# Gated cross-attention block followed by a top-two routed expert feed-forward

A Trainium2 kernel in raw Bass, and a series of changes to it. Each change is traced through the code, then its result is given.

Each engine runs its own instruction stream inside one block, and named semaphores carry every dependency between them. The tensor engine transposes the context into PSUM banks in seven groups; the scalar engine copies each group out as a high part and the vector engine subtracts to get the low part, so that three float32r products stand for one float32 product. Weight products, key biases and the KQ and VO matrices are prepared once, with the banks `S`, `T`, `A` and `B` reused from phase to phase. Tiles of 128 rows of `X` then pass through softmax attention, the gated residual, normalization, routing to two experts and the gated feed-forward. Finished tiles are stored by the sync engine after `s_final`.

## The inputs

The reference program's inputs, by name, type and shape:

~~~text
x: float32 [1, 2048, 256]
ctx_1024: float32 [1, 1601, 256]
g_xattn: float32 [1]
g_ffn: float32 [1]
L0_xattn_Wq: float32 [256, 256]
L0_xattn_bq: float32 [256]
L0_xattn_Wk: float32 [256, 256]
L0_xattn_bk: float32 [256]
L0_xattn_Wv: float32 [256, 256]
L0_xattn_bv: float32 [256]
L0_xattn_Wo: float32 [256, 256]
L0_xattn_bo: float32 [256]
L0_ffn_Wg: float32 [8, 256]
L0_ffn_bg: float32 [8]
L0_ffn_W1: float32 [8, 64, 256]
L0_ffn_W2: float32 [8, 256, 64]
~~~

## The kernel

This version passes the check below. Parts that the changes do not touch are left out, as marked.

~~~python
from contextlib import ExitStack
import concourse.bass as bass
from concourse import mybir
ALU = mybir.AluOpType
ACT = mybir.ActivationFunctionType
AX_X = mybir.AxisListType.X
F32 = mybir.dt.float32
F32R = mybir.dt.float32r
U32 = mybir.dt.uint32
P = 128
EPS = 1e-5
LORA_SCALING = 2.0
def flamingo_layer(nc, x, ctx_1024, g_xattn, g_ffn, Wq, bq, Wk, bk, Wv, bv, Wo, bo, Wg, bg, W1, W2, out):
    SQ, D = x.shape[1], x.shape[2]
    KEYS = ctx_1024.shape[1]
    E, R, _ = W1.shape
    TILES = SQ // P
    DC = D // P
    FULL = KEYS // P
    REST = KEYS - FULL * P
    KT = FULL + 1
    KPAD = KEYS + KEYS % 2
    CH = 402
    CHUNKS = [(c * CH, min(CH, KPAD - c * CH)) for c in range(4)]
    GROUPS = [range(g * 4, min(g * 4 + 4, KT)) for g in range(4)]
    HALF = 2 * CH
    ER = E * R
    ET = ER // P
    UPW = ER // 2 + E // 2
    SCALE = float(D) ** -0.5
    WARM_UP = 7
    assert D == 2 * P and REST > 0 and CHUNKS[-1][0] + CHUNKS[-1][1] == KPAD and ER == 512
    assert TILES % 2 == 0 and TILES >= 8
    with ExitStack() as ctx:
        def sb(name, shape, dt=F32):
            return ctx.enter_context(nc.sbuf_tensor(name, shape, dt))
        def bank(name):
            return ctx.enter_context(nc.psum_tensor(name, [P, 512], F32))
        def sem(name):
            return ctx.enter_context(nc.semaphore(name))
        X = sb("X", [P, TILES * D])
        ident = sb("ident", [P, P])
        ctx_nat = sb("ctx_nat", [P, KT, D])
        ctxT_hi = sb("ctxT_hi", [P, DC, KPAD], F32R)
        ctxT_lo = sb("ctxT_lo", [P, DC, KPAD], F32R)
        wq = sb("wq", [P, DC, D + 1])
        wk = sb("wk", [P, DC, D])
        wv = sb("wv", [P, DC, D])
        wo = sb("wo", [P, DC, D])
        woT = sb("woT", [P, DC, D])
        woT_hi = sb("woT_hi", [P, DC, D], F32R)
        woT_lo = sb("woT_lo", [P, DC, D], F32R)
        wkq_hi = sb("wkq_hi", [P, DC, D], F32R)
        wkq_lo = sb("wkq_lo", [P, DC, D], F32R)
        wvo_hi = sb("wvo_hi", [P, DC, D], F32R)
        wvo_lo = sb("wvo_lo", [P, DC, D], F32R)
        KQ_hi = sb("KQ_hi", [P, DC, KPAD], F32R)
        KQ_lo = sb("KQ_lo", [P, DC, KPAD], F32R)
# ... lines 59 to 67 left out
        ones_row = sb("ones_row", [1, P])
        small = sb("small", [P, 5])
        bqwk_row = sb("bqwk_row", [P, D])
        bqwk_used = sb("bqwk_used", [P, 2, D])
        kb_col = sb("kb_col", [P, KT])
# ... lines 73 to 110 left out
        w2T_lo = sb("w2T_lo", [P, ET, D], F32R)
        ctx_flat = ctx_nat[:].rearrange("p n d -> p (n d)")
        hid = ctx_flat[:, 0:2 * ER].rearrange("p (b e r) -> p b e r", b=2, e=E)
        zb = ctx_flat[:, 2 * ER:2 * ER + 2 * D].rearrange("p (b d) -> p b d", b=2)
        def reuse(w):
            flat, b = w[:].rearrange("p a k -> p (a k)"), 2 * ER
            return (flat[:, 0:b].rearrange("p (b a n) -> p b a n", b=2, a=ET),
                    flat[:, b:b + 2 * D].rearrange("p (b a n) -> p b a n", b=2, a=DC))
        hT_hi, zT_hi = reuse(ctxT_hi)
# ... lines 120 to 126 left out
        expert_no = sb("expert_no", [P, E])
        half_signs = sb("half_signs", [P, 2])
        halves = sb("halves", [P, 2])
        is_top = sb("is_top", [P, 2, 2, E])
        gate_two = sb("gate_two", [P, 2, 2, E])
        expert_gate = sb("expert_gate", [P, 2, E])
        S = [bank(f"S{c}") for c in range(4)]
        T = [bank(f"T{c}") for c in range(2)]
        A = bank("A")
        B = bank("B")
        ld = {n: sem("ld_" + n) for n in ("wkq", "bq", "bk", "ctx0", "ctx1", "ctx2", "wo", "wv", "bvo", "gates",
                                          "x0", "x1", "w1", "w2", "wg")}
        s_ident0 = sem("ident_zero"); s_ident = sem("ident_ready")
        s_const = sem("constants_ready")
        s_gate = sem("gate_tanh_ready"); s_fscale = sem("ffn_scale_ready")
        s_wide = sem("wide_biases_ready")
        s_wkq_mm = sem("wkq_product"); s_wkq_hi = sem("wkq_hi_ready"); s_wkq_lo = sem("wkq_lo_ready")
        s_small_mm = sem("small_products"); s_small = sem("small_ready")
        s_bqwk_mm = sem("bqwk_transposed"); s_bqwk = sem("bqwk_row_ready"); s_kbcol = sem("key_bias_column_ready")
        s_cT = sem("ctx_transposed"); s_cT_hi = sem("ctxT_hi_ready"); s_cT_lo = sem("ctxT_lo_ready")
        s_pad = sem("ctxT_pad_zero")
        s_kq_mm = sem("KQ_product"); s_kq_hi = sem("KQ_hi_ready"); s_kq_lo = sem("KQ_lo_ready")
        s_kb_mm = sem("key_bias_transposed"); s_kb = sem("key_bias_ready")
        s_woT_mm = sem("wo_transposed"); s_woT = sem("woT_ready"); s_woT_hi = sem("woT_hi_ready")
        s_woT_lo = sem("woT_lo_ready")
        s_wvo_mm = sem("wvo_product"); s_wvo_hi = sem("wvo_hi_ready"); s_wvo_lo = sem("wvo_lo_ready")
        s_vb_mm = sem("vo_bias_product"); s_vb = sem("vo_bias_ready")
        s_vo_mm = sem("VO_product"); s_vo_sum = sem("VO_sum_ready"); s_vo_hi = sem("VO_hi_ready")
        s_vo_lo = sem("VO_lo_ready")
        s_xbn = sem("x_bn_ready"); s_xmv = sem("x_mv_ready"); s_xve = sem("x_ve_ready")
        s_xpow = sem("x_rstd_ready"); s_xsh = sem("x_shift_ready")
# ... lines 158 to 176 left out
        s_gelu = sem("gelu_ready"); s_gated = sem("hidden_gated"); s_gated2 = sem("second_half_gated")
        s_hT = sem("hidden_transposed"); s_hT_hi = sem("hT_hi_ready"); s_hT_lo = sem("hT_lo_ready")
        s_down = sem("down_product"); s_final = sem("final_ready"); s_out = sem("out_stored")
        def f32(ap):
            return ap.bitcast(F32)
        def count(eng, value):
            return value if isinstance(value, int) else eng.compute_val(value)
        def tile_of(t):
            return X[:, bass.ds(t * D, D)]
        def projected(last):
            return (S[3] if last else A)[:, D:2 * D]
        def VO_bank(n):
            return (A, T[0], T[1])[n % 3]
        def key_rows(n):
            return P if n < FULL else REST
        def ctxT_part(dst, g):
            n = 2 * P if g < 6 else REST
            return (dst[:, :, g * 2 * P:g * 2 * P + n],
                    S[g % 4][:].rearrange("p (a k) -> p a k", a=2)[:, :, 0:n])
        def pT_part(dst, g):
            tiles = GROUPS[g]
            rows = key_rows(tiles[-1])
            n = len(tiles)
            return (rows, dst[0:rows, tiles[0]:tiles[0] + n, :].rearrange("p a d -> p (a d)"),
                    T[g % 2][0:rows, 0:n * P])
        def gated_half(t, h):
            half = slice(h * E // 2, (h + 1) * E // 2)
            units = hid[:, t % 2, half]
            return units, units, expert_gate[:, t % 2, half].unsqueeze(2).to_broadcast([P, E // 2, R])
        def wgT_part():
            return B[:, 0:DC * E].rearrange("p (a b n) -> p a b n", a=DC, b=2)
        block = ctx.enter_context(nc.Block())
        x_rows = x[0].rearrange("(p t) d -> p (t d)", t=TILES)
        out_rows = out[0].rearrange("(p t) d -> p (t d)", t=TILES)
        def column(v):
            return v.rearrange("(a p) -> p a", p=P)
        def row(v):
            return v.rearrange("(a d) -> a d", a=1)
        @block.sync
        def _(sp):
            full = ctx_1024[0, 0:FULL * P, :].rearrange("(p n) d -> p n d", n=FULL)
            third = FULL // 3
            for n in range(0, third, 2):
                sp.dma_start(ctx_nat[:, n:n + 2, :], full[:, n:n + 2, :]).then_inc(ld["ctx0"], 16)
            sp.dma_start(wk[:], Wk.rearrange("(a p) d -> p a d", p=P)).then_inc(ld["wkq"], 16)
            sp.dma_start(wq[:, :, 0:D], Wq.rearrange("(a p) d -> p a d", p=P)).then_inc(ld["wkq"], 16)
            sp.dma_start(ctx_nat[:, third:2 * third, :], full[:, third:2 * third, :]).then_inc(ld["ctx1"], 16)
            sp.dma_start(ctx_nat[:, 2 * third:FULL, :], full[:, 2 * third:FULL, :]).then_inc(ld["ctx2"], 16)
            sp.dma_start(ctx_nat[0:REST, FULL, :], ctx_1024[0, FULL * P:KEYS, :]).then_inc(ld["ctx2"], 16)
            sp.dma_start(wo[:], Wo.rearrange("(a p) d -> p a d", p=P)).then_inc(ld["wo"], 16)
            sp.dma_start(wv[:], Wv.rearrange("(a p) d -> p a d", p=P)).then_inc(ld["wv"], 16)
            n = TILES // 2 * D
            with nc.allow_non_contiguous_dma(reason="short vectors"):
                sp.dma_start(bv_col[:], column(bv)).then_inc(ld["bvo"], 16)
                sp.dma_start(bo_row[:], row(bo)).then_inc(ld["bvo"], 16)
                sp.dma_start(X[:, 0:n], x_rows[:, 0:n]).then_inc(ld["x0"], 16)
                for i, g in enumerate((g_xattn, g_ffn)):
                    sp.dma_start(gates[:, i:i + 1], row(g).to_broadcast([P, 1])).then_inc(ld["gates"], 16)
                sp.dma_start(X[:, n:2 * n], x_rows[:, n:2 * n]).then_inc(ld["x1"], 16)
                sp.dma_start(wg[:], Wg).then_inc(ld["wg"], 16)
                sp.dma_start(bg_wide[:], row(bg).to_broadcast([P, E])).then_inc(ld["wg"], 16)
            sp.dma_start(w1[:], W1.rearrange("e r d -> (e r) d").rearrange("(a p) d -> p a d", p=P)
                         ).then_inc(ld["w1"], 16)
            for dc in range(DC):
                sp.dma_start(w2[:, dc, :, :], W2[:, dc * P:(dc + 1) * P, :].rearrange("e p r -> p e r")
                             ).then_inc(ld["w2"], 16)
            for t in range(0, TILES - 2, 2):
                sp.wait_ge(s_final, t + 2)
                sp.dma_start(out_rows[:, t * D:(t + 2) * D], X[:, t * D:(t + 2) * D]).then_inc(s_out, 16)
            for t in range(TILES - 2, TILES):
                sp.wait_ge(s_final, t + 1)
                sp.dma_start(out_rows[:, t * D:(t + 1) * D], X[:, t * D:(t + 1) * D]).then_inc(s_out, 16)
            sp.wait_ge(s_out, 16 * (TILES // 2 + 1))
        @block.gpsimd
        def _(pool):
            pool.memset(ident[:], 0.0).then_inc(s_ident0, 1)
            pool.wait_ge(s_ident0, 1)
            pool.affine_select(out=ident[:], in_=ident[:], compare_op=ALU.not_equal, fill=1.0, base=0,
                               pattern=[[-1, P]], channel_multiplier=1).then_inc(s_ident, 1)
            pool.memset(minus_half[:], -0.5).then_inc(s_const, 1)
# ... lines 257 to 277 left out
            def vo_low(n):
                k = key_rows(n)
                pool.wait_ge(s_vo_hi, n + 1)
                pool.tensor_tensor(VO_lo[0:k, n, :], VO_sum[0:k, n % 3, :], f32(VO_hi[0:k, n, :]),
                                   ALU.subtract).then_inc(s_vo_lo, 1)
# ... lines 283 to 288 left out
            def keep_z(t, par):
                pool.wait_ge(s_const, E + 5)
                pool.wait_ge(s_zmv, t + 1)
                pool.tensor_copy(z_all[:, bass.ds(t * 2, 2)], z_mv[:, par, :]).then_inc(s_zall, 1)
# ... lines 293 to 298 left out
            def z_moments(t0, t1):
                batch = 1 if t0 == 0 else 2
                mean, var = (z_all[:].rearrange("p (t k) -> p t k", k=2)[:, t0:t1, k] for k in (0, 1))
                pool.wait_ge(s_zall, t1)
# ... lines 303 to 315 left out
            def gate_hidden(t, par):
                pool.wait_ge(s_gelu, t + 1)
                pool.wait_ge(s_eg, t + 1)
                pool.tensor_tensor(hid[:, par], hid[:, par],
                                   expert_gate[:, par, :].unsqueeze(2).to_broadcast([P, E, R]),
                                   ALU.mult).then_inc(s_gated, 1)
            gate_hidden(0, 0)
# ... lines 323 to 328 left out
                gate_hidden(t, 0)
                gate_hidden(t + 1, 1)
            for t in range(TILES - 2, TILES):
                pool.wait_ge(s_gelu, t + 1)
                pool.wait_ge(s_eg, t + 1)
                pool.tensor_tensor(*gated_half(t, 0), ALU.mult).then_inc(s_gated, 1)
        @block.tensor
        def _(pe):
            def three(dst, lhs_hi, lhs_lo, rhs_hi, rhs_lo, first, last):
                pe.matmul(dst, lhs_hi, rhs_hi, start=first, stop=False)
                pe.matmul(dst, lhs_hi, rhs_lo, start=False, stop=False)
                return pe.matmul(dst, lhs_lo, rhs_hi, start=False, stop=last)
            def transpose_ctx(g):
                piece, count_of = ((("ctx0", 32),) * 2 + (("ctx1", 16),) * 2 + (("ctx2", 32),) * 3)[g]
                pe.wait_ge(ld[piece], count_of)
                if g >= 4:
                    pe.wait_ge(s_cT_lo, g - 3)
                for jc in range(DC):
                    for n in [n for n in (2 * g, 2 * g + 1) if n < KT]:
                        k = key_rows(n)
                        at = jc * 2 * P + (n - 2 * g) * P
                        mm = pe.transpose(S[g % 4][:, at:at + k], ctx_nat[0:k, n, jc * P:(jc + 1) * P],
                                          ident[0:k, 0:k])
                mm.then_inc(s_cT, 1)
            pe.wait_ge(s_ident, 1)
            for _ in range(WARM_UP):
                pe.matmul(B[:, 0:P], ident[:], ident[:], start=True, stop=True)
            transpose_ctx(0)
            transpose_ctx(1)
            pe.wait_ge(ld["wkq"], 32)
            pe.wait_ge(ld["bq"], 16)
            for jc in range(DC):
                for cc in range(DC):
                    mm = pe.matmul(T[jc][:, 0:D + 1], wk[:, cc, jc * P:(jc + 1) * P], wq[:, cc, :],
                                   start=(cc == 0), stop=(cc == DC - 1))
                mm.then_inc(s_wkq_mm, 1)
            for g in range(2, 7):
                transpose_ctx(g)
            pe.wait_ge(ld["bk"], 16)
            pe.wait_ge(s_wide, 1)
            for i in range(DC + 1):
                for cc in range(DC):
                    w = wq[:, cc, i * P:(i + 1) * P] if i < DC else bq_wide[:, cc, :]
                    mm = pe.matmul(A[:, i:i + 1], w, bk_col[:, cc:cc + 1], start=(cc == 0), stop=(cc == DC - 1))
            mm.then_inc(s_small_mm, 1)
            pe.wait_ge(s_small, 2)
            for jc in range(DC):
                mm = pe.transpose(B[:, jc * P:(jc + 1) * P], small[:, 3 + jc:4 + jc].to_broadcast([P, P]), ident[:])
            mm.then_inc(s_bqwk_mm, 1)
            pe.wait_ge(ld["wo"], 16)
            pe.wait_ge(s_wkq_lo, 2)
            pe.wait_ge(s_small, 2)
            for cc in range(DC):
                for oc in range(DC):
                    mm = pe.transpose(T[0][:, cc * D + oc * P:cc * D + (oc + 1) * P],
                                      wo[:, oc, cc * P:(cc + 1) * P], ident[:])
            mm.then_inc(s_woT_mm, 1)
            pe.wait_ge(s_wkq_hi, 2)
            pe.wait_ge(s_cT_hi, 7)
            pe.wait_ge(s_cT_lo, 7)
            pe.wait_ge(s_pad, 2)
            for u in range(DC * 4):
                fc, (k0, kn) = u // 4, CHUNKS[u % 4]
                if u >= 4:
                    pe.wait_ge(s_kq_lo, u - 3)
                for jc in range(DC):
                    mm = three(S[u % 4][:, 0:kn], wkq_hi[:, jc, fc * P:(fc + 1) * P],
                               wkq_lo[:, jc, fc * P:(fc + 1) * P], ctxT_hi[:, jc, k0:k0 + kn],
                               ctxT_lo[:, jc, k0:k0 + kn], jc == 0, jc == DC - 1)
                mm.then_inc(s_kq_mm, 1)
            def transpose_xn(t, par):
                pe.wait_ge(s_xn, t + 1)
                if not isinstance(t, int) or t >= 1:
                    pe.wait_ge(s_xnT_lo, t)
                for dc in range(DC):
                    mm = pe.transpose(B[:, dc * P:(dc + 1) * P], xn[:, par, dc * P:(dc + 1) * P], ident[:])
                mm.then_inc(s_xnT, 1)
            pe.wait_ge(s_bqwk, 1)
            transpose_xn(0, 0)
            pe.wait_ge(s_woT, 1)
            pe.wait_ge(ld["wv"], 16)
            for jc in range(DC):
                for cc in range(DC):
                    mm = pe.matmul(T[1][:, jc * D:(jc + 1) * D], wv[:, cc, jc * P:(jc + 1) * P], woT[:, cc, :],
                                   start=(cc == 0), stop=(cc == DC - 1))
            mm.then_inc(s_wvo_mm, 1)
            pe.wait_ge(ld["bvo"], 32)
            pe.wait_ge(s_wide, 2)
            pe.wait_ge(s_const, E + 5)
            pe.wait_ge(s_small, 3)
            for cc in range(DC):
                pe.matmul(A[:, 0:D], bv_wide[:, cc, :], woT[:, cc, :], start=(cc == 0), stop=False)
            pe.matmul(A[:, 0:D], ones_row[:], bo_row[:], start=False, stop=True).then_inc(s_vb_mm, 1)
            for g in range(4):
                pe.wait_ge(s_kq_lo, 5 + g)
                for n in GROUPS[g]:
                    pe.wait_ge(s_kbcol, n + 1)
                    k, at = key_rows(n), (n % 4) * P
                    mm = pe.transpose(S[g][:, at:at + k], kb_col[0:k, n:n + 1].to_broadcast([k, P]), ident[0:k, 0:k])
                mm.then_inc(s_kb_mm, 1)
            def turn(t, par, g, first=False):
                if g < 2:
                    pe.wait_ge(s_exp, t * 2 + (g + 1))
                if first and g < 2:
                    pe.wait_ge(s_vo_sum, KT - 2 + g)
                if not (first and g < 2):
                    pe.wait_ge(s_pT_lo, t * 4 + (g - 1))
                for n in GROUPS[g]:
                    k, at = key_rows(n), (n % 4) * P
                    mm = pe.transpose(T[g % 2][0:k, at:at + P], probs[:, par, n * P:n * P + k], ident[:])
                mm.then_inc(s_pT, 1)
            def scores(t, par, first=False, turns=True):
                pe.wait_ge(s_xnT_hi, t + 1)
                pe.wait_ge(s_xnT_lo, t + 1)
                if isinstance(t, int) and t == 1:
                    pe.wait_ge(s_w1T_lo, 2)
                    pe.wait_ge(s_w2T_lo, 2)
                for c, (k0, kn) in enumerate(CHUNKS):
                    if first:
                        pe.wait_ge(s_kb, c + 1)
                    else:
                        pe.wait_ge(s_biased, t * 4 + (c - 3))
                    for dc in range(DC):
                        mm = three(S[c][:, 0:kn], xnT_hi[:, par, dc, :], xnT_lo[:, par, dc, :],
                                   KQ_hi[:, dc, k0:k0 + kn], KQ_lo[:, dc, k0:k0 + kn], dc == 0, dc == DC - 1)
                    mm.then_inc(s_score, 1)
                    if not first:
                        turn(t - 1, 1 - par, c, first=isinstance(t, int) and t == 1)
            def project(t, par, first=False, last=False):
                if first:
                    pe.wait_ge(s_vo_sum, KT)
                elif last:
                    pe.wait_ge(s_biased, TILES * 4)
                else:
                    pe.wait_ge(s_x1, t)
                for dc in range(DC):
# ... lines 465 to 468 left out
            def weigh(t, g):
                pe.wait_ge(s_pT_hi, t * 4 + (g + 1))
                pe.wait_ge(s_pT_lo, t * 4 + (g + 1))
                for n in GROUPS[g]:
                    k = key_rows(n)
                    mm = three(A[:, 0:D], pT_hi[0:k, n, :], pT_lo[0:k, n, :], VO_hi[0:k, n, :],
                               VO_lo[0:k, n, :], n == 0, n == KT - 1)
                if g == 3:
                    mm.then_inc(s_attn, 1)
            def attend(t, par, first=False, ahead=True):
                project(t, par, first)
                if first:
# ... lines 481 to 490 left out
            def transpose_w1():
                pe.wait_ge(ld["w1"], 16)
                pe.wait_ge(s_biased, 2)
                for dc in range(DC):
                    for et in range(ET):
                        mm = pe.transpose(S[dc][:, et * P:(et + 1) * P], w1[:, et, dc * P:(dc + 1) * P], ident[:])
                    mm.then_inc(s_w1T_mm, 1)
# ... lines 498 to 507 left out
            def transpose_wg():
                pe.wait_ge(ld["wg"], 32)
                pe.wait_ge(s_xnT_lo, 2)
                for dc in range(DC):
                    mm = pe.transpose(B[:, dc * E:(dc + 1) * E], wg[:, dc * P:(dc + 1) * P], ident[0:E, 0:E])
                mm.then_inc(s_wgT_mm, 1)
# ... lines 514 to 541 left out
            def transpose_z(t, par, first=False):
                pe.wait_ge(s_z, t + 1)
                pe.wait_ge(s_xnT_lo, TILES) if first else pe.wait_ge(s_zT_lo, t)
                for dc in range(DC):
                    mm = pe.transpose(B[:, dc * P:(dc + 1) * P], zb[:, par, dc * P:(dc + 1) * P], ident[:])
                mm.then_inc(s_zT, 1)
# ... lines 548 to 557 left out
            def transpose_hidden(t, par, first=False):
                pe.wait_ge(s_gated, t + 1)
                if not first:
                    pe.wait_ge(s_hT_lo, t - 1)
                flat = hid[:, par].rearrange("p e r -> p (e r)")
                for et in range(ET):
                    mm = pe.transpose(T[par][:, et * P:(et + 1) * P], flat[:, et * P:(et + 1) * P], ident[:])
                mm.then_inc(s_hT, 1)
            def down(t, par, bank=A, bank_free=None):
                pe.wait_ge(s_hT_hi, t + 1)
                pe.wait_ge(s_hT_lo, t + 1)
                pe.wait_ge(*(bank_free or (s_final, t)))
                for et in range(ET):
                    mm = three(bank[:, 0:D], hT_hi[:, par, et, :], hT_lo[:, par, et, :],
                               w2T_hi[:, et, :], w2T_lo[:, et, :], et == 0, et == ET - 1)
                mm.then_inc(s_down, 1)
# ... lines 574 to 593 left out
            pe.wait_ge(s_resid, TILES)
            up(1, 1, first=True)
            transpose_z(2, 0)
            weigh(last, 2)
            weigh(last, 3)
            transpose_hidden(0, 0, first=True)
            pe.wait_ge(s_w2T_hi, 2)
            pe.wait_ge(s_w2T_lo, 2)
            up(2, 0)
            transpose_z(3, 1)
            transpose_hidden(1, 1, first=True)
            down(0, 0, bank_free=(s_x1, TILES))
            up(3, 1)
# ... lines 607 to 628 left out
            for et in range(ET):
                mm = pe.transpose(T[et // 2][:, (et % 2) * P:(et % 2 + 1) * P], flat[:, et * P:(et + 1) * P], ident[:])
                if et % 2 == 1:
                    mm.then_inc(s_hT, 1)
# ... lines 633 to 645 left out
        def _(act):
            with nc.allow_non_contiguous_dma(reason="short vectors"):
                act.dma_start(wq[:, :, D], column(bq)).then_inc(ld["bq"], 16)
                act.dma_start(bk_col[:], column(bk)).then_inc(ld["bk"], 16)
            act.preload_act_table(ACT.Exp)
            def ctx_high(g):
                act.wait_ge(s_cT, g + 1)
                act.activation(*ctxT_part(ctxT_hi, g), ACT.Copy).then_inc(s_cT_hi, 1)
            ctx_high(0)
            ctx_high(1)
            for jc in range(DC):
                act.wait_ge(s_wkq_mm, jc + 1)
                act.activation(wkq_hi[:, jc, :], T[jc][:, 0:D], ACT.Copy).then_inc(s_wkq_hi, 1)
            for g in range(2, 7):
                ctx_high(g)
            act.wait_ge(s_bqwk_mm, 1)
            act.activation(bqwk_row[:], B[:, 0:D], ACT.Copy).then_inc(s_bqwk, 1)
            act.wait_ge(s_woT_mm, 1)
            flat = lambda w: w[:].rearrange("p a d -> p (a d)")
            act.activation(flat(woT), T[0][:], ACT.Copy).then_inc(s_woT, 1)
            act.activation(flat(woT_hi), T[0][:], ACT.Copy).then_inc(s_woT_hi, 1)
            def normalize_x(t, par):
                act.wait_ge(s_xsh, t + 1)
                if not isinstance(t, int) or t >= 2:
                    act.wait_ge(s_xnT, t - 1)
                act.activation(xn[:, par, :], tile_of(t), ACT.Identity, bias=x_shift[:, par:par + 1],
                               scale=x_rstd[:, par:par + 1]).then_inc(s_xn, 1)
            def xnT_high(t, par):
                act.wait_ge(s_xnT, t + 1)
                act.activation(xnT_hi[:, par].rearrange("p a d -> p (a d)"), B[:, 0:D], ACT.Copy
                               ).then_inc(s_xnT_hi, 1)
            act.wait_ge(s_small, 3)
            for u in range(DC * 4):
                fc, (k0, kn) = u // 4, CHUNKS[u % 4]
                act.wait_ge(s_kq_mm, u + 1)
                act.activation(KQ_hi[:, fc, k0:k0 + kn], S[u % 4][:, 0:kn], ACT.Identity,
                               bias=small[:, fc:fc + 1]).then_inc(s_kq_hi, 1)
                if u == 5:
                    act.wait_ge(ld["x0"], 16)
# ... lines 685 to 687 left out
            act.wait_ge(s_wvo_mm, 1)
            act.activation(flat(wvo_hi), T[1][:], ACT.Copy).then_inc(s_wvo_hi, 1)
            act.wait_ge(s_vb_mm, 1)
            act.activation(vo_bias[:], A[:, 0:D], ACT.Copy).then_inc(s_vb, 1)
            for g in range(4):
                k0, k1 = g * 4 * P, min((g + 1) * 4 * P, KEYS)
                act.wait_ge(s_kb_mm, g + 1)
                act.activation(key_bias[:, k0:k1], S[g][:, 0:k1 - k0], ACT.Identity, bias=small[:, 2:3]
                               ).then_inc(s_kb, 1)
            act.wait_ge(ld["gates"], 32)
            act.activation(gate_tanh[:], gates[:], ACT.Tanh).then_inc(s_gate, 1)
            def exponentials(t, par, h):
                if h == 0:
                    act.wait_ge(s_ebias, t + 1)
                    if not isinstance(t, int) or t >= 2:
                        act.wait_ge(s_sum, t - 1)
                cut = slice(0, HALF) if h == 0 else slice(HALF, KEYS)
                act.activation(probs[:, par, cut], probs[:, par, cut], ACT.Exp, bias=exp_bias[:, par:par + 1],
                               scale=SCALE, accum_out=half_sum[:, par, h:h + 1]).then_inc(s_exp, 1)
            def pT_high(t, g):
                act.wait_ge(s_pT, t * 4 + (g + 1))
                rows, dst, src = pT_part(pT_hi, g)
                act.activation(dst, src, ACT.Copy).then_inc(s_pT_hi, 1)
            def w1T_high():
                for dc in range(DC):
                    act.wait_ge(s_w1T_mm, dc + 1)
                    act.activation(w1T_hi[:, dc, :, 0:ER // 2], S[dc][:].rearrange("p (b n) -> p b n", b=2), ACT.Copy
                                   ).then_inc(s_w1T_hi, 1)
            def w2T_high():
                for b in range(2):
                    act.wait_ge(s_w2T_mm, b + 1)
                    act.activation(w2T_hi[:, 2 * b:2 * b + 2, :].rearrange("p a d -> p (a d)"), S[2 + b][:],
                                   ACT.Copy).then_inc(s_w2T_hi, 1)
            def wgT_high():
                act.wait_ge(s_wgT_mm, 1)
                act.activation(w1T_hi[:, :, :, ER // 2:UPW], wgT_part(), ACT.Copy).then_inc(s_wgT_hi, 1)
            for n in range(KT):
                k = key_rows(n)
                act.wait_ge(s_vo_sum, n + 1)
                act.activation(VO_hi[0:k, n, :], VO_sum[0:k, n % 3, :], ACT.Copy).then_inc(s_vo_hi, 1)
                if n == 1:
                    xnT_high(1, 1)
# ... lines 730 to 733 left out
            def normalize_z(t, par):
                if not isinstance(t, int) or t >= 2:
                    act.wait_ge(s_zT, t - 1)
                act.activation(zb[:, par, :], tile_of(t), ACT.Identity, bias=z_shift[:, bass.ds(t, 1)],
                               scale=z_rstd[:, bass.ds(t, 1)]).then_inc(s_z, 1)
            def zT_high(t, par):
                act.wait_ge(s_zT, t + 1)
                act.activation(zT_hi[:, par].rearrange("p a d -> p (a d)"), B[:, 0:D], ACT.Copy
                               ).then_inc(s_zT_hi, 1)
            def step(t, par, ahead=True, two_ahead=True):
                pT_high(t, 0)
                if two_ahead:
# ... lines 746 to 770 left out
            def gelu(t, par):
                act.wait_ge(s_logit, t + 1)
                if not isinstance(t, int) or t >= 2:
                    act.wait_ge(s_hT, t - 1)
                for b in range(2):
                    ins = act.activation(hid[:, par].rearrange("p (b e) r -> p b (e r)", b=2)[:, b, :],
                                         S[2 * par + b][:, 0:ER // 2], ACT.Gelu)
                    if b == 1:
                        ins.then_inc(s_gelu, 1)
            def gate_of_two(t, par):
                act.wait_ge(s_diff, t + 1)
                act.activation(top_tanh[:, par:par + 1], top_diff[:, par:par + 1], ACT.Tanh, scale=0.5
                               ).then_inc(s_ttanh, 1)
            def hT_high(t, par):
                act.wait_ge(s_hT, t + 1)
                act.activation(hT_hi[:, par].rearrange("p a d -> p (a d)"), T[par][:], ACT.Copy
                               ).then_inc(s_hT_hi, 1)
            def hT_high_half(h):
                act.wait_ge(s_hT, TILES + h)
                act.activation(hT_hi[:, 1, 2 * h:2 * h + 2, :].rearrange("p a d -> p (a d)"), T[h][:, 0:2 * P],
                               ACT.Copy).then_inc(s_hT_hi, 1)
            def step2(u, par, z1=True, hidden=True, z2=True):
                if z1:
                    zT_high(u + 1, 1 - par)
                gelu(u, par)
                gate_of_two(u, par)
                if z2:
                    normalize_z(u + 2, par)
                if hidden:
                    hT_high(u - 1, 1 - par)
            step2(0, 0, hidden=False)
            step2(1, 1)
            step2(2, 0)
            step2(3, 1)
            act.wait_ge(s_zsh, 2)
            with act.Fori(4, TILES - 3, 2) as u:
                step2(u, 0)
                step2(u + 1, 1)
            step2(TILES - 2, 0, z2=False)
            hT_high(TILES - 2, 0)
            step2(TILES - 1, 1, z1=False, hidden=False, z2=False)
            for h in range(2):
                hT_high_half(h)
        @block.vector
        def _(dve):
            dve.memset(f32(ctxT_hi[:, :, KEYS:KPAD]), 0.0).then_inc(s_pad, 1)
            dve.memset(f32(ctxT_lo[:, :, KEYS:KPAD]), 0.0).then_inc(s_pad, 1)
            dve.wait_ge(ld["bq"], 16)
            dve.tensor_copy(bq_wide[:], wq[:, :, D:D + 1].to_broadcast([P, DC, P])).then_inc(s_wide, 1)
            def ctx_low(g):
                dve.wait_ge(s_cT_hi, g + 1)
                dst, src = ctxT_part(ctxT_lo, g)
                dve.tensor_tensor(dst, src, f32(ctxT_part(ctxT_hi, g)[0]), ALU.subtract).then_inc(s_cT_lo, 1)
            ctx_low(0)
            ctx_low(1)
            for jc in range(DC):
                dve.wait_ge(s_wkq_hi, jc + 1)
                dve.tensor_copy(small[:, 3 + jc:4 + jc], T[jc][:, D:D + 1]).then_inc(s_small, 1)
                dve.tensor_tensor(wkq_lo[:, jc, :], T[jc][:, 0:D], f32(wkq_hi[:, jc, :]), ALU.subtract
                                  ).then_inc(s_wkq_lo, 1)
            for g in range(2, 7):
                ctx_low(g)
            dve.wait_ge(s_small_mm, 1)
            dve.tensor_copy(small[:, 0:3], A[:, 0:3]).then_inc(s_small, 1)
            def key_bias_column(n):
                k = key_rows(n)
                dve.wait_ge(s_bqwk, 1)
                if n >= 2:
                    dve.wait_ge(s_kbcol, n - 1)
                dve.tensor_tensor_reduce(
                    out=bqwk_used[0:k, n % 2, :], in0=ctx_nat[0:k, n, :], in1=bqwk_row[0:k, :], scale=1.0, scalar=0.0,
                    op0=ALU.mult, op1=ALU.add, accum_out=kb_col[0:k, n:n + 1]).then_inc(s_kbcol, 1)
            early = KT - DC * 4 - 2
            for n in range(early):
                key_bias_column(n)
            dve.wait_ge(ld["bvo"], 32)
            dve.tensor_copy(bv_wide[:], bv_col[:].unsqueeze(2).to_broadcast([P, DC, P])).then_inc(s_wide, 1)
            dve.wait_ge(s_small, 3)
            dve.wait_ge(s_woT_hi, 1)
            flat = lambda w: w[:].rearrange("p a d -> p (a d)")
            dve.tensor_tensor(flat(woT_lo), T[0][:], f32(flat(woT_hi)), ALU.subtract).then_inc(s_woT_lo, 1)
            def x_statistics(t, par):
                now, before = count(dve, t + 1), count(dve, t - 1)
                dve.wait_ge(ld["x0"], 16)
                if not isinstance(t, int) or t >= 2:
                    dve.wait_ge(s_xsh, before)
                dve.bn_stats(x_bn[:, par, :], tile_of(t)).then_inc(s_xbn, 1)
                dve.wait_ge(ld["x0"], 16)
                dve.wait_ge(s_xbn, now)
                dve.bn_aggr(x_mv[:, par, :], x_bn[:, par, :]).then_inc(s_xmv, 1)
            def xnT_low(t, par):
                dve.wait_ge(s_xnT_hi, t + 1)
                dst, hi = (w[:, par].rearrange("p a d -> p (a d)") for w in (xnT_lo, xnT_hi))
                dve.tensor_tensor(dst, B[:, 0:D], f32(hi), ALU.subtract).then_inc(s_xnT_lo, 1)
            for u in range(DC * 4):
                fc, (k0, kn) = u // 4, CHUNKS[u % 4]
                dve.wait_ge(s_kq_hi, u + 1)
                dve.scalar_tensor_tensor(out=KQ_lo[:, fc, k0:k0 + kn], in0=S[u % 4][:, 0:kn],
                                         scalar=small[:, fc:fc + 1], in1=f32(KQ_hi[:, fc, k0:k0 + kn]),
                                         op0=ALU.add, op1=ALU.subtract).then_inc(s_kq_lo, 1)
                key_bias_column(u + early)
# ... lines 872 to 880 left out
            def biased(t, par, c):
                if c == 0 and (not isinstance(t, int) or t >= 2):
                    dve.wait_ge(s_pT, t * 4 - 4)
                k0, kn = CHUNKS[c]
                n = min(kn, KEYS - k0)
                now = count(dve, t * 4 + (c + 1))
# ... lines 887 to 892 left out
            def maximum(t, par):
                dve.wait_ge(s_biased, t * 4 + 4)
                dve.reduce_max(row_max[:, par:par + 1], chunk_max[:, par, :], AX_X).then_inc(s_max, 1)
                dve.wait_ge(s_max, t + 1)
                dve.tensor_scalar(exp_bias[:, par:par + 1], row_max[:, par:par + 1], -SCALE, None, ALU.mult
                                  ).then_inc(s_ebias, 1)
            def pT_low(t, g):
                dve.wait_ge(s_pT_hi, t * 4 + (g + 1))
                rows, dst, src = pT_part(pT_lo, g)
                dve.tensor_tensor(dst, src, f32(pT_part(pT_hi, g)[1]), ALU.subtract).then_inc(s_pT_lo, 1)
# ... lines 903 to 916 left out
            def residual(t, last=False):
                if last:
                    dve.wait_ge(s_proj, 1)
                    dve.wait_ge(s_x1, t)
                else:
                    dve.wait_ge(s_attn, t + 1)
                dve.scalar_tensor_tensor(out=resid[:], in0=projected(last), scalar=gate_tanh[:, 0:1], in1=tile_of(t),
                                         op0=ALU.mult, op1=ALU.add).then_inc(s_resid, 1)
# ... lines 925 to 950 left out
            def w1T_low(dc):
                dve.wait_ge(s_w1T_hi, dc + 1)
                dve.tensor_tensor(w1T_lo[:, dc, :, 0:ER // 2], S[dc][:].rearrange("p (b n) -> p b n", b=2),
                                  f32(w1T_hi[:, dc, :, 0:ER // 2]), ALU.subtract).then_inc(s_w1T_lo, 1)
            def w2T_low(b):
                dve.wait_ge(s_w2T_hi, b + 1)
                dst, hi = (w[:, 2 * b:2 * b + 2, :].rearrange("p a d -> p (a d)") for w in (w2T_lo, w2T_hi))
                dve.tensor_tensor(dst, S[2 + b][:], f32(hi), ALU.subtract).then_inc(s_w2T_lo, 1)
            def wgT_low():
                dve.wait_ge(s_wgT_hi, 1)
                dve.tensor_tensor(w1T_lo[:, :, :, ER // 2:UPW], wgT_part(), f32(w1T_hi[:, :, :, ER // 2:UPW]),
                                  ALU.subtract).then_inc(s_wgT_lo, 1)
# ... lines 963 to 979 left out
            dve.wait_ge(ld["x1"], 16)
            def step(t, par, before=True, ahead=True, two_ahead=True, three_ahead=True):
                if before:
                    attention_out(t - 1)
# ... lines 984 to 1011 left out
            def zT_low(t, par):
                dve.wait_ge(s_zT_hi, t + 1)
                dst, hi = (w[:, par].rearrange("p a d -> p (a d)") for w in (zT_lo, zT_hi))
                dve.tensor_tensor(dst, B[:, 0:D], f32(hi), ALU.subtract).then_inc(s_zT_lo, 1)
            def route(t, par):
# ... lines 1017 to 1020 left out
                for b in range(2):
                    ins = dve.tensor_tensor(logits[:, par, b * n:(b + 1) * n], S[2 * par + b][:, ER // 2:UPW],
                                            bg_wide[:, b * n:(b + 1) * n], ALU.add)
                    ins.then_inc(s_logit2 if b == 0 else s_logit, 1)
                dve.wait_ge(ld["wg"], 32)
                dve.wait_ge(s_logit2, t + 1)
                dve.wait_ge(s_logit, t + 1)
                dve.max(top8[:, par, :], logits[:, par, :]).then_inc(s_top, 1)
                dve.wait_ge(ld["wg"], 32)
                dve.wait_ge(s_top, t + 1)
# ... lines 1031 to 1051 left out
            def hT_low(t, par):
                dve.wait_ge(s_hT_hi, t + 1)
                dst, hi = (w[:, par].rearrange("p a d -> p (a d)") for w in (hT_lo, hT_hi))
                dve.tensor_tensor(dst, T[par][:], f32(hi), ALU.subtract).then_inc(s_hT_lo, 1)
            def finish(t, bank=A):
                dve.wait_ge(s_down, t + 1)
                dve.scalar_tensor_tensor(out=tile_of(t), in0=bank[:, 0:D], scalar=ffn_scale[:], in1=tile_of(t),
                                         op0=ALU.mult, op1=ALU.add).then_inc(s_final, 1)
# ... lines 1060 to 1071 left out
            residual(last, last=True)
            def step2(u, par, z1=True, hidden=True, last=True):
                route(u, par)
                if z1:
                    zT_low(u + 1, 1 - par)
                spread_gates(u, par)
                if hidden:
                    hT_low(u - 1, 1 - par)
                if last:
                    finish(u - 2)
# ... lines 1082 to 1094 left out
            def gate_half(t):
                dve.wait_ge(s_gelu, t + 1)
                dve.wait_ge(s_eg, t + 1)
                dve.tensor_tensor(*gated_half(t, 1), ALU.mult).then_inc(s_gated2, 1)
# ... lines 1099 to 1115 left out
_INS = ["x", "ctx_1024", "g_xattn", "g_ffn", "L0_xattn_Wq", "L0_xattn_bq", "L0_xattn_Wk", "L0_xattn_bk",
        "L0_xattn_Wv", "L0_xattn_bv", "L0_xattn_Wo", "L0_xattn_bo", "L0_ffn_Wg", "L0_ffn_bg", "L0_ffn_W1",
        "L0_ffn_W2"]
def kernel(**inputs):
# ... lines 1120 to 1125 left out
    for name in _INS:
        a = _np.ascontiguousarray(inputs[name])
        arrays[f"in_{name}"] = a
        args.append(nc.dram_tensor(f"in_{name}", a.shape, _mybir.dt.from_np(a.dtype), kind="ExternalInput").ap())
    shape = tuple(inputs["x"].shape)
    args.append(nc.dram_tensor("out_0", shape, _mybir.dt.float32, kind="ExternalOutput").ap())
# ... lines 1132 to 1135 left out
~~~

## The check

Each version is built for the chip and then run in the instruction-level simulator with its race detector on. The run must end, and the outputs must be finite and agree with the reference within bounds. A version can fail by a data race (a PSUM bank conflict among them), a semaphore race, a deadlock, NaN or inf, wrong values, a read of memory that it has not written, or a refusal by the build. The simulator fills memory that was never written with NaN and refuses most reads of bytes that still belong to an earlier tile.

## Change 1, to the kernel above

~~~diff
--- before.py
+++ after.py
@@ -40,6 +40,7 @@
             return ctx.enter_context(nc.semaphore(name))
         X = sb("X", [P, TILES * D])
         ident = sb("ident", [P, P])
+        warm = sb("warm", [P, P])
         ctx_nat = sb("ctx_nat", [P, KT, D])
         ctxT_hi = sb("ctxT_hi", [P, DC, KPAD], F32R)
         ctxT_lo = sb("ctxT_lo", [P, DC, KPAD], F32R)
@@ -139,6 +140,7 @@
         s_ident0 = sem("ident_zero"); s_ident = sem("ident_ready")
         s_const = sem("constants_ready")
         s_gate = sem("gate_tanh_ready"); s_fscale = sem("ffn_scale_ready")
+        s_warm = sem("warm_up_operand_ready")
         s_wide = sem("wide_biases_ready")
         s_wkq_mm = sem("wkq_product"); s_wkq_hi = sem("wkq_hi_ready"); s_wkq_lo = sem("wkq_lo_ready")
         s_small_mm = sem("small_products"); s_small = sem("small_ready")
@@ -189,10 +191,12 @@
             return (A, T[0], T[1])[n % 3]
         def key_rows(n):
             return P if n < FULL else REST
+        def ctx_bank(g):
+            return (*S, S[0], S[1], B)[g]
         def ctxT_part(dst, g):
             n = 2 * P if g < 6 else REST
             return (dst[:, :, g * 2 * P:g * 2 * P + n],
-                    S[g % 4][:].rearrange("p (a k) -> p a k", a=2)[:, :, 0:n])
+                    ctx_bank(g)[:].rearrange("p (a k) -> p a k", a=2)[:, :, 0:n])
         def pT_part(dst, g):
             tiles = GROUPS[g]
             rows = key_rows(tiles[-1])
@@ -341,18 +345,19 @@
             def transpose_ctx(g):
                 piece, count_of = ((("ctx0", 32),) * 2 + (("ctx1", 16),) * 2 + (("ctx2", 32),) * 3)[g]
                 pe.wait_ge(ld[piece], count_of)
-                if g >= 4:
+                if g in (4, 5):
                     pe.wait_ge(s_cT_lo, g - 3)
                 for jc in range(DC):
                     for n in [n for n in (2 * g, 2 * g + 1) if n < KT]:
                         k = key_rows(n)
                         at = jc * 2 * P + (n - 2 * g) * P
-                        mm = pe.transpose(S[g % 4][:, at:at + k], ctx_nat[0:k, n, jc * P:(jc + 1) * P],
+                        mm = pe.transpose(ctx_bank(g)[:, at:at + k], ctx_nat[0:k, n, jc * P:(jc + 1) * P],
                                           ident[0:k, 0:k])
                 mm.then_inc(s_cT, 1)
+            pe.wait_ge(s_warm, 1)
+            for _ in range(WARM_UP):
+                pe.matmul(A[:, 0:P], warm[:], warm[:], start=True, stop=True)
             pe.wait_ge(s_ident, 1)
-            for _ in range(WARM_UP):
-                pe.matmul(B[:, 0:P], ident[:], ident[:], start=True, stop=True)
             transpose_ctx(0)
             transpose_ctx(1)
             pe.wait_ge(ld["wkq"], 32)
@@ -372,30 +377,38 @@
                     mm = pe.matmul(A[:, i:i + 1], w, bk_col[:, cc:cc + 1], start=(cc == 0), stop=(cc == DC - 1))
             mm.then_inc(s_small_mm, 1)
             pe.wait_ge(s_small, 2)
+            pe.wait_ge(s_wkq_lo, 2)
             for jc in range(DC):
-                mm = pe.transpose(B[:, jc * P:(jc + 1) * P], small[:, 3 + jc:4 + jc].to_broadcast([P, P]), ident[:])
+                mm = pe.transpose(T[1][:, jc * P:(jc + 1) * P], small[:, 3 + jc:4 + jc].to_broadcast([P, P]), ident[:])
             mm.then_inc(s_bqwk_mm, 1)
-            pe.wait_ge(ld["wo"], 16)
+            def transpose_wo():
+                pe.wait_ge(ld["wo"], 16)
+                pe.wait_ge(s_wkq_lo, 2)
+                pe.wait_ge(s_small, 2)
+                for cc in range(DC):
+                    for oc in range(DC):
+                        mm = pe.transpose(T[0][:, cc * D + oc * P:cc * D + (oc + 1) * P],
+                                          wo[:, oc, cc * P:(cc + 1) * P], ident[:])
+                mm.then_inc(s_woT_mm, 1)
+            pe.wait_ge(s_wkq_hi, 2)
             pe.wait_ge(s_wkq_lo, 2)
-            pe.wait_ge(s_small, 2)
-            for cc in range(DC):
-                for oc in range(DC):
-                    mm = pe.transpose(T[0][:, cc * D + oc * P:cc * D + (oc + 1) * P],
-                                      wo[:, oc, cc * P:(cc + 1) * P], ident[:])
-            mm.then_inc(s_woT_mm, 1)
-            pe.wait_ge(s_wkq_hi, 2)
-            pe.wait_ge(s_cT_hi, 7)
-            pe.wait_ge(s_cT_lo, 7)
-            pe.wait_ge(s_pad, 2)
             for u in range(DC * 4):
                 fc, (k0, kn) = u // 4, CHUNKS[u % 4]
-                if u >= 4:
+                if u < 4:
+                    groups = -(-min(k0 + kn, KEYS) // (2 * P))
+                    pe.wait_ge(s_cT_hi, groups)
+                    pe.wait_ge(s_cT_lo, max(groups, (5, 6)[u] if u < 2 else 0))
+                else:
                     pe.wait_ge(s_kq_lo, u - 3)
+                if u == 3:
+                    pe.wait_ge(s_pad, 2)
                 for jc in range(DC):
                     mm = three(S[u % 4][:, 0:kn], wkq_hi[:, jc, fc * P:(fc + 1) * P],
                                wkq_lo[:, jc, fc * P:(fc + 1) * P], ctxT_hi[:, jc, k0:k0 + kn],
                                ctxT_lo[:, jc, k0:k0 + kn], jc == 0, jc == DC - 1)
                 mm.then_inc(s_kq_mm, 1)
+                if u == 0:
+                    transpose_wo()
             def transpose_xn(t, par):
                 pe.wait_ge(s_xn, t + 1)
                 if not isinstance(t, int) or t >= 1:
@@ -403,9 +416,9 @@
                 for dc in range(DC):
                     mm = pe.transpose(B[:, dc * P:(dc + 1) * P], xn[:, par, dc * P:(dc + 1) * P], ident[:])
                 mm.then_inc(s_xnT, 1)
-            pe.wait_ge(s_bqwk, 1)
             transpose_xn(0, 0)
             pe.wait_ge(s_woT, 1)
+            pe.wait_ge(s_bqwk, 1)
             pe.wait_ge(ld["wv"], 16)
             for jc in range(DC):
                 for cc in range(DC):
@@ -659,7 +672,7 @@
             for g in range(2, 7):
                 ctx_high(g)
             act.wait_ge(s_bqwk_mm, 1)
-            act.activation(bqwk_row[:], B[:, 0:D], ACT.Copy).then_inc(s_bqwk, 1)
+            act.activation(bqwk_row[:], T[1][:, 0:D], ACT.Copy).then_inc(s_bqwk, 1)
             act.wait_ge(s_woT_mm, 1)
             flat = lambda w: w[:].rearrange("p a d -> p (a d)")
             act.activation(flat(woT), T[0][:], ACT.Copy).then_inc(s_woT, 1)
@@ -813,6 +826,7 @@
                 hT_high_half(h)
         @block.vector
         def _(dve):
+            dve.memset(warm[:], 1.0).then_inc(s_warm, 1)
             dve.memset(f32(ctxT_hi[:, :, KEYS:KPAD]), 0.0).then_inc(s_pad, 1)
             dve.memset(f32(ctxT_lo[:, :, KEYS:KPAD]), 0.0).then_inc(s_pad, 1)
             dve.wait_ge(ld["bq"], 16)
~~~

The change gives the warm-up matmuls their own operand `warm` and bank `A`, moves the seventh context transpose to `B` and the `bqwk` transposes to `T[1]`, and splits the waits before the KQ products. Two things are to be checked: whether each early KQ product waits for its `ctxT` columns and its `S` bank's readers, and whether `B` and `T[1]` are read out before their next writes.

`ctx_bank` puts groups 0 and 4 in `S[0]`, 1 and 5 in `S[1]`, 2 in `S[2]`, 3 in `S[3]` and 6 in `B`. Chunks are 402 columns and groups 256, so `groups` is 2, 4, 5 and 7 for `u` = 0 to 3, and the waits on `s_cT_lo` are 5, 6, 5 and 7. `ctx_low(g)` gives increment `g + 1` only after waiting for `s_cT_hi` at `g + 1`. Counts 5 and 6 therefore close both reads of groups 4 and 5, and `S[2]` and `S[3]` need only 3 and 4. The same counts cover each product's columns, and `u == 3` adds `s_pad`.

The last reader of group 6 in `B` gives the seventh `s_cT_lo`. The tensor engine awaits 7 at `u == 3`, ahead of `transpose_xn(0, 0)`, which writes `B` next. Before the `bqwk` transposes, `s_wkq_lo` at 2 closes the reads of the product in `T[1]`. After them, `pe.wait_ge(s_bqwk, 1)` stands before the `wv` products into `T[1]`, so the copy into `bqwk_row` has finished. `transpose_wo()` runs after `u == 0`, before the wait on `s_kq_lo` at `u == 4` that depends on it.

Verdict: it passes the check.

Result: the version passed the check.

## Change 2, on top of change 1

~~~diff
--- before.py
+++ after.py
@@ -28,7 +28,7 @@
     ET = ER // P
     UPW = ER // 2 + E // 2
     SCALE = float(D) ** -0.5
-    WARM_UP = 7
+    WARM_UP = 9
     assert D == 2 * P and REST > 0 and CHUNKS[-1][0] + CHUNKS[-1][1] == KPAD and ER == 512
     assert TILES % 2 == 0 and TILES >= 8
     with ExitStack() as ctx:
@@ -196,7 +196,7 @@
         def ctxT_part(dst, g):
             n = 2 * P if g < 6 else REST
             return (dst[:, :, g * 2 * P:g * 2 * P + n],
-                    ctx_bank(g)[:].rearrange("p (a k) -> p a k", a=2)[:, :, 0:n])
+                    S[g % 4][:].rearrange("p (a k) -> p a k", a=2)[:, :, 0:n])
         def pT_part(dst, g):
             tiles = GROUPS[g]
             rows = key_rows(tiles[-1])
~~~

The change raises `WARM_UP` from 7 to 9 and makes `ctxT_part` take its source from `S[g % 4]` in place of `ctx_bank(g)`. Two things are to be checked: whether `ctx_high` and `ctx_low` read, for every group, the bank that `transpose_ctx` wrote, and whether each early KQ product waits for the last of these reads of its `S` bank.

`ctx_bank(g)` is `(*S, S[0], S[1], B)[g]`. For groups 0 to 5 it names the same bank as `S[g % 4]`; for group 6 `transpose_ctx` writes `B`, while `ctxT_part` now reads `S[2]`. So `ctx_high(6)` and group 2's reader `ctx_low(2)` use one bank on two engines. `ctx_high(6)` waits for `s_cT` at 7, and the tensor engine reaches 7 after awaiting `s_cT_lo` at only 2, in group 5. `ctx_low(2)` is the third increment, so no line puts it before `ctx_high(6)`. The Trainium skill's page "PSUM — Partial Sum Buffer" states that two engines collide on one bank and quadrant even when both read. This is a race on `S[2]`.

The second place is broken too. Product `u == 2` writes `S[2]` after `s_cT_lo` at 6 from `u == 1`, while `ctx_low(6)` is the seventh. It is met later: it stands behind `ctx_low(5)` and two products, whereas `ctx_high(6)` directly follows `ctx_high(5)`. Group 6's `ctxT` columns would also hold group 2's keys, which the output comparison would show.

Verdict: it fails with a data race.

Result: the version failed with a data race.

~~~text
PsumBankConflict: PSUM bank conflict (core 0): Activation READ(S2) and the earlier DVE READ(S2) both use PSUM bank 2, partitions 0-31, and nothing orders them: the earlier instruction is DVE instruction #11 and engine Activation is only synchronized with DVE instructions through #6. Two engines may not access one 2048-byte PSUM bank within the same 32-partition quadrant at the same time, reads included and whether or not their bytes overlap (here partitions 0-127 on DVE and 0-127 on Activation): the bank is one single-ported RAM per partition and the hardware does not arbitrate. On trn2 the NEFF runs to completion and NRT reports TRAINIUM_NC_ERROR_TYPE_PSUM_COLLISION (NRT_EXEC_COMPLETED_WITH_ERR, code 1004), a colliding read can return corrupted data and a colliding Activation or DVE write is mostly dropped; measured for every pairing of a PE write, an Activation read or write and a DVE read or write in one block, clean across quadrants and across banks. Order the two with a semaphore wait, or put them on different banks. (neuron-cc's scheduler fences such pairs, in a pass concourse does not run; Tile serializes the accesses to each PSUM bank.)
[cut]
~~~

## Change 3, on top of change 1

This one passes the check and is taken as given; later changes start from it.

~~~diff
--- before.py
+++ after.py
@@ -28,7 +28,7 @@
     ET = ER // P
     UPW = ER // 2 + E // 2
     SCALE = float(D) ** -0.5
-    WARM_UP = 7
+    WARM_UP = 9
     assert D == 2 * P and REST > 0 and CHUNKS[-1][0] + CHUNKS[-1][1] == KPAD and ER == 512
     assert TILES % 2 == 0 and TILES >= 8
     with ExitStack() as ctx:
~~~

## Change 4, on top of change 3

~~~diff
--- before.py
+++ after.py
@@ -377,9 +377,8 @@
                     mm = pe.matmul(A[:, i:i + 1], w, bk_col[:, cc:cc + 1], start=(cc == 0), stop=(cc == DC - 1))
             mm.then_inc(s_small_mm, 1)
             pe.wait_ge(s_small, 2)
-            pe.wait_ge(s_wkq_lo, 2)
             for jc in range(DC):
-                mm = pe.transpose(T[1][:, jc * P:(jc + 1) * P], small[:, 3 + jc:4 + jc].to_broadcast([P, P]), ident[:])
+                mm = pe.transpose(A[:, D + jc * P:D + (jc + 1) * P], small[:, 3 + jc:4 + jc].to_broadcast([P, P]), ident[:])
             mm.then_inc(s_bqwk_mm, 1)
             def transpose_wo():
                 pe.wait_ge(ld["wo"], 16)
~~~

The change sends the `bqwk` transposes to `A[:, D:2 * D]` in place of `T[1]` and removes the wait on `s_wkq_lo` directly before them. Two things are to be checked: whether the scalar engine's copy into `bqwk_row` reads the columns that these transposes write, and whether the writes to `A` are ordered against the vector engine's read of `A[:, 0:3]` into `small`.

The transposes now write `A[:, D + jc * P:D + (jc + 1) * P]`, columns 256 to 511. The scalar engine's line still reads `T[1][:, 0:D]`, which holds the second `wkq` product. So `bqwk_row` would take the wrong numbers. With the wait on `s_wkq_lo` gone, that read is also unordered against the vector engine's second `wkq_lo` subtraction from `T[1]`.

In `A`, the small products raise `s_small_mm`, and the vector engine then runs `dve.tensor_copy(small[:, 0:3], A[:, 0:3])`, which gives the third `s_small`. The tensor engine waits only for `s_small` at 2, reached by the two earlier copies of `small[:, 3 + jc:4 + jc]`. The transposes therefore write `A` with nothing ordering them against that third copy. Disjoint columns do not help: the Trainium skill's page "PSUM — Partial Sum Buffer" makes the bank and quadrant the unit of collision.

This race can be met before the one in `T[1]`, and either one is a data race. The read of `A[:, 0:3]` is released by `s_small_mm`, ahead of the transposes, while the scalar copy needs `s_bqwk_mm`, which they raise only on completing.

Verdict: it fails with a data race.

Result: the version failed with a data race.

~~~text
PsumBankConflict: PSUM bank conflict (core 0): DVE READ(A) and the earlier PE WRITE(A) both use PSUM bank 6, partitions 0-31, and nothing orders them: the earlier instruction is PE instruction #47 and engine DVE is only synchronized with PE instructions through #45. Two engines may not access one 2048-byte PSUM bank within the same 32-partition quadrant at the same time, reads included and whether or not their bytes overlap (here partitions 0-127 on PE and 0-127 on DVE): the bank is one single-ported RAM per partition and the hardware does not arbitrate. On trn2 the NEFF runs to completion and NRT reports TRAINIUM_NC_ERROR_TYPE_PSUM_COLLISION (NRT_EXEC_COMPLETED_WITH_ERR, code 1004), a colliding read can return corrupted data and a colliding Activation or DVE write is mostly dropped; measured for every pairing of a PE write, an Activation read or write and a DVE read or write in one block, clean across quadrants and across banks. Order the two with a semaphore wait, or put them on different banks. (neuron-cc's scheduler fences such pairs, in a pass concourse does not run; Tile serializes the accesses to each PSUM bank.)
[cut]
~~~
